# A change to a kernel

A Trainium2 kernel in raw Bass. Each change is traced through the code before it is run; then its result is given, and at the end why.

## The inputs

From the reference program:

~~~python
kernel_name = 'mk_conv_seq_d4_conv_nhwc768_r2_fec910'
~~~

The reference program's inputs, by name, type and shape:

~~~text
x: float32 [2, 64, 64, 384]
L0_conv_w1: float32 [2, 8, 48, 48]
L0_conv_b1: float32 [2, 8, 48]
L0_conv_w2: float32 [2, 8, 48, 48]
L0_conv_b2: float32 [2, 8, 48]
L1_conv_w1: float32 [2, 8, 48, 48]
L1_conv_b1: float32 [2, 8, 48]
L1_conv_w2: float32 [2, 8, 48, 48]
L1_conv_b2: float32 [2, 8, 48]
L2_conv_w1: float32 [8, 48, 48, 2]
L2_conv_b1: float32 [8, 48, 2]
L2_conv_w2: float32 [8, 48, 48, 2]
L2_conv_b2: float32 [8, 48, 2]
L3_conv_w1: float32 [2, 8, 48, 48]
L3_conv_b1: float32 [2, 8, 48]
L3_conv_w2: float32 [2, 8, 48, 48]
L3_conv_b2: float32 [2, 8, 48]
~~~

## The kernel

This version passes the check below. Parts that the changes do not touch are left out, as marked.

~~~python
import numpy as np
B, H, W, C = 2, 64, 64, 384
NB = 8
BS = C // NB
P = 128
NT = C // P
HP = H // 2
KW = W // 2 + 1
Q = 64
TOK = H * W
MODES = KW * H
BANK = 512
UNIT = 2 * BANK
UNITS = 4
HALF = 64
ROWS = HALF + BS
PAIRS = NB // 2
LAMBDA = 0.01
S1_BANK = 3
S1_UNITS = -(-HP // (2 * S1_BANK))
T1_UNITS = -(-KW // 2)
GROUPS = [7, 7, 7, 6, 6]
STEPS = PAIRS * len(GROUPS)
STEP_COLS = 2 * H * max(GROUPS)
INV_UNITS = 4
HP_UNIT = HP // INV_UNITS
ITEMS = 2 * len(GROUPS)
A_SLOTS = 7
C_SLOTS, R_SLOTS = 9, 4
L3_LAG = 2
G_SLOTS, SPLIT_SLOTS, OUT_SLOTS = 6, 3, 4
PREP_OPERANDS, PREP_STEPS = 6, 18
def step_of(n):
    q = n // PAIRS
    return q, n % PAIRS, sum(GROUPS[:q]), GROUPS[q]
def inverse_banks(u):
    return 2 * u + 1, (2 * u + 2) % (2 * INV_UNITS)
def bank_modes(m):
    return [0, KW - 1, 1, 2, 3] if m == 0 else list(range(4 * m, 4 * m + 4))
def order():
    o = []
    for i in range(B):
        o += [("S1", i, u, t) for u in range(S1_UNITS) for t in range(NT)]
        if i == 0:
            o += [("PR",)]
        o += [("T1", i, v) for v in range(T1_UNITS)]
        for n in range(STEPS + 4):
            if n < STEPS:
                o += [("S2", i, n)]
            if n >= 4:
                o += [("TA", i, n - 4)]
            if 0 <= n - 1 < STEPS:
                o += [("S3", i, n - 1)]
            if 0 <= n - 2 < STEPS:
                o += [("S4", i, n - 2)]
        o += inverse_order(i)
    o += [("CF", 0, h) for h in range(2)]
    for z in range(ITEMS + 2):
        if z < ITEMS:
            o += [("H1", z, 0), ("H1", z, 1)]
        if z >= 2:
            o += [("CI", z - 2, 0)]
        if z < ITEMS:
            if z + 1 < ITEMS:
                o += [("CF", z + 1, 0)]
            o += [("H2", z, 0), ("H1", z, 2), ("H1", z, 3)]
            if z + 1 < ITEMS:
                o += [("CF", z + 1, 1)]
        if z >= 2:
            o += [("CI", z - 2, 1)]
        if z < ITEMS:
            o += [("H2", z, 1)]
    for i in range(B):
        for n in range(STEPS + L3_LAG + 1):
            if n < STEPS:
                o += [("3L2", i, n)]
            if 0 <= n - L3_LAG < STEPS:
                o += [("3L3", i, n - L3_LAG)]
            if n < STEPS:
                o += [("4L2", i, n)]
            if 0 <= n - L3_LAG < STEPS:
                o += [("4L3", i, n - L3_LAG)]
            if 0 <= n - L3_LAG - 1 < STEPS:
                o += [("TC", i, n - L3_LAG - 1)]
        o += last_inverse_order(i)
    return o
def inverse_order(i):
    def s(stage, t):
        return [(stage, i, t, u) for u in range(INV_UNITS)]
    def interleaved(t):
        return [key for pair in zip(s("6A", t), s("2A", t + 1)) for key in pair]
    return s("5A", 0) + s("5A", 1) + s("2A", 0) + s("5A", 2) + interleaved(0) + interleaved(1) + s("6A", 2)
def last_inverse_order(i):
    o = [("5C", i, t, u) for t in range(2) for u in range(INV_UNITS)]
    for n in range(NT * INV_UNITS + 2):
        if n < NT * INV_UNITS:
            o += [("2C", i, n // INV_UNITS, n % INV_UNITS)]
        if n >= 2:
            o += [("6C", i, (n - 2) // INV_UNITS, (n - 2) % INV_UNITS)]
        if n == INV_UNITS - 1:
            o += [("5C", i, 2, u) for u in range(INV_UNITS)]
    return o
class Plan:
    VECTOR = {"PR", "TA", "2C"}
    SCALAR = {"S2", "S3", "H1", "3L2", "3L3", "TC"}
    def __init__(self):
        self.order = order()
        self.unit = {key: n for n, key in enumerate(self.order)}
        self.vec, self.act, v, a = {}, {}, 0, 0
        for key in self.order:
            lone = key[0] == "T1" and key[2] == T1_UNITS - 1 or key[0] == "CI" and key[2] == 1
            if key[0] not in self.SCALAR and not (key[0] == "S1" and key[2] == S1_UNITS - 1):
                v += 1
                self.vec[key] = v
            if key[0] not in self.VECTOR and not lone:
                a += 1
                self.act[key] = a
def constants():
    def cos(a, n):
        return np.cos(2 * np.pi * (a % n) / n).round(17) + 0.0
    def sin(a, n):
        a = a % n
        s = np.sin(2 * np.pi * a / n)
        return np.where((2 * a) % n == 0, 0.0, s)
# ... lines 125 to 160 left out
    parts = {"identity": np.eye(P), "dft_w": dft_w, "dft_h": dft_h, "inv_h": inv_h, "inv_h_flip": inv_h_flip,
             "inv_w": inv_w, "inv_w_flip": inv_w_flip}
    parts = {n: a.reshape(P, -1).astype(np.float32) for n, a in parts.items()}
# ... lines 164 to 167 left out
def build(nc, x, consts, fwd_c_dram, inv_c_dram, conv_w3, conv_w4, conv_bias, l1_w3, l1_bias, l1_q, l1_e, l1_t,
# ... lines 169 to 174 left out
    ALU = mybir.AluOpType
    ACT = mybir.ActivationFunctionType
    plan = Plan()
    ctx = ExitStack()
    with ctx:
        def sb(name, n):
            return ctx.enter_context(nc.sbuf_tensor(name, [P, n], F32))
        def sem(name):
            return ctx.enter_context(nc.semaphore(name))
        def dram(name, shape):
            return nc.dram_tensor(name, shape, F32, kind="Internal").ap()
# ... lines 186 to 188 left out
        update = dram("update", (B, C + 1, MODES))
# ... lines 190 to 192 left out
        RX = sb("RX", NT * HP * P)
        ra_at = nc.sbuf_base
        RA = sb("RA", (A_SLOTS + 4) * STEP_COLS)
        rb_at = nc.sbuf_base
        RB = sb("RB", KW * PAIRS * ROWS)
        RD = sb("RD", KW * C)
        RW = sb("RW", W3 + W4 + NB)
        const = sb("const", consts.shape[1])
        inv_w_parts = ctx.enter_context(nc.sbuf_tensor("inv_w_parts", [P, 2, P], F32R))
        folds = sb("folds", 2 * H)
        small = sb("small", 2 + NB)
        def cst(name):
            at, n = const_at[name]
            return const[:, at:at + n]
# ... lines 207 to 209 left out
        X = RX[:, :].rearrange("p (h c) -> p h c", c=C)
        def A(t):
            n = P * KW
            return RD[:, t * n:(t + 1) * n].rearrange("p (r k) -> p r k", k=KW)
        def padded(k):
            a = RB[:, k * PAIRS * ROWS:(k + 1) * PAIRS * ROWS]
            return bass.AP(a.tensor, a.offset, [list(a.ap[0]), [ROWS, PAIRS], [HALF, 2], [1, BS]])
        Bpair = RB[:, :].rearrange("p (k g r) -> p k g r", g=PAIRS, r=ROWS)
        D = RD[:, :].rearrange("p (k c) -> p k c", c=C)
        def E(t):
            n = P * HP
            return RB[:, t % 2 * n:(t % 2 + 1) * n].rearrange("p (r h) -> p r h", h=HP)
        def G(t, v):
            at = 2 * P * HP + (INV_UNITS * t + v) % G_SLOTS * UNIT
            return RB[:, at:at + UNIT]
        assert 2 * P * HP + G_SLOTS * UNIT <= KW * PAIRS * ROWS
        def ra(slot, cols):
            return RA[:, slot * STEP_COLS:slot * STEP_COLS + cols]
        def modes_a(i, n):
            return ra((i * STEPS + n) % A_SLOTS, 2 * H * step_of(n)[3])
        def shrunk(slot, nk):
            return ra(A_SLOTS + slot, 2 * H * nk)
        def hidden(slot):
            return ra(A_SLOTS + 2 + slot, STEP_COLS)
        def modes_c(i, n):
            at = (i * STEPS + n + 6) % C_SLOTS * STEP_COLS
            return RX[:, at:at + 2 * H * step_of(n)[3]]
        def update_c(i, n):
            at = (C_SLOTS + (i * STEPS + n) % R_SLOTS) * STEP_COLS
            return RX[:, at:at + 2 * H * step_of(n)[3]]
        assert (C_SLOTS + R_SLOTS) * STEP_COLS <= NT * HP * P
        AN = [RA[:, t * MODES:(t + 1) * MODES] for t in range(NT)]
# ... lines 242 to 246 left out
        def split(t, v):
            return split_g[(INV_UNITS * t + v) % SPLIT_SLOTS]
        def out_slot(i, t, v):
            at = 2 * P * HP + ((i * NT + t) * INV_UNITS + v) % OUT_SLOTS * UNIT
            return RB[:, at:at + UNIT]
# ... lines 252 to 257 left out
        N = STEP_COLS // 2
        def y(q, s):
            at = (q % 2 * 4 + s) * NT * N
            return RX[:, at:at + NT * N].rearrange("p (t n) -> p t n", t=NT)[:, :, 0:H * GROUPS[q]]
        def in_region(region, at, sizes):
            views = []
            for n in sizes:
                views.append(region[:, at:at + n])
                at += n
            return views
# ... lines 268 to 274 left out
        def by_pair(a):
            return a.rearrange("p (g n) -> p g n", n=N)
# ... lines 277 to 279 left out
        s_of = [by_pair(a) for a in in_region(RB, 2 * PAIRS * N, [PAIRS * N] * 2)]
        s_sum = [by_pair(a) for a in in_region(RB, 2 * P * HP, [PAIRS * N] * 2)]
# ... lines 282 to 290 left out
        psum = ctx.enter_context(nc.psum_tensor("psum", [P, UNITS * UNIT], F32))
        def unit(key):
            at = plan.unit[key] % UNITS * UNIT
            return psum[:, at:at + UNIT]
        def banks(key):
            return unit(key).rearrange("p (a n) -> p a n", a=2)
        filled = sem("filled")
        vec_emptied = sem("vec_emptied")
# ... lines 299 to 314 left out
        y_loaded = [sem(f"y_loaded{s}") for s in range(2)]
        y_summed = sem("y_summed")
        y_joined = sem("y_joined")
        an_loaded = [sem(f"an_loaded{s}") for s in range(2)]
        s_joined = sem("s_joined")
# ... lines 320 to 326 left out
        def wait_filled(eng, key):
            eng.wait_ge(filled, plan.unit[key] + 1)
        def wait_emptied(eng, key):
            if key in plan.vec:
                eng.wait_ge(vec_emptied, plan.vec[key])
            if key in plan.act:
                eng.wait_ge(act_emptied, plan.act[key])
        def a_stores(i, n):
            s = i * STEPS + n
            return sum(32 + 16 * (m % STEPS % PAIRS == 0) for m in range(s % A_SLOTS, s + 1, A_SLOTS))
        def wait_modes_stored(eng, i, n):
            eng.wait_ge(modes_stored[(i * STEPS + n) % A_SLOTS], a_stores(i, n))
        def wait_all_modes_stored(eng, i):
            for n in range(STEPS - A_SLOTS, STEPS):
                wait_modes_stored(eng, i, n)
        def updates_a(i, n):
            return i * STEPS + n + 1
# ... lines 344 to 362 left out
        def wait_updated_c(eng, *key):
            eng.wait_ge(updated, c_count[key])
        def edge_of(n):
            q, _, k0, nk = step_of(n)
            return 0 if q == 0 else nk - 1 if q == len(GROUPS) - 1 else None
        block = ctx.enter_context(nc.Block())
        @block.sync
        def _(sp):
            sp.dma_start(const[:, :], consts).then_inc(consts_loaded, 16)
            def load_x(i, u):
                h = slice(2 * S1_BANK * u, min(HP, 2 * S1_BANK * (u + 1)))
                sp.dma_start(X[:, h], x[i].rearrange("(h p) c -> p h c", p=P)[:, h]).then_inc(x_loaded[u], 16)
# ... lines 375 to 379 left out
            def mirror(i, q):
                nk, k0 = GROUPS[q], sum(GROUPS[:q])
                for g in range(PAIRS):
                    wait_modes_stored(sp, i, q * PAIRS + g)
                dst = mirrored[i, :, k0 * H:(k0 + nk) * H].rearrange("c (k h) -> k c h", h=H)
                sp.dma_start(dst, spectrum[i, C:0:-1, k0:k0 + nk, 1].rearrange("c k h -> k c h")
                             ).then_inc(mirrored_stored[q], 16)
            def load_y(q):
                nk, k0 = GROUPS[q], sum(GROUPS[:q])
                sp.wait_ge(mirrored_stored[q], 16 * B)
                for i in range(B):
                    for t in range(NT):
                        sp.dma_start(y(q, 2 * i)[:, t].rearrange("p (k h) -> p k h", h=H),
                                     spectrum[i, t * P:(t + 1) * P, k0:k0 + nk, 0]).then_inc(y_loaded[q % 2], 16)
                    sp.dma_start(y(q, 2 * i + 1), mirrored[i, :, k0 * H:(k0 + nk) * H].rearrange("(t p) n -> p t n", p=P)
                                 ).then_inc(y_loaded[q % 2], 16)
            def load_an(z):
                q, b = z // 2, z % 2
                n0, n = sum(GROUPS[:q]) * H, GROUPS[q] * H
                src = flipped[b].rearrange("(g s c) n -> s c g n", s=2, c=BS)
                for s in range(2):
                    sp.dma_start(an[b][s * HALF:s * HALF + BS, :, 0:n], src[s, :, :, n0:n0 + n]
                                 ).then_inc(an_loaded[b], 16)
            def load_conv(n):
                a = conv_at[n]
                sp.dma_start(a[:, 0:W3], conv_w3[n]).then_inc(conv_loaded[n], 16)
                sp.dma_start(a[0:ROWS, W3:W3 + W4], conv_w4[n]).then_inc(conv_loaded[n], 16)
                sp.dma_start(a[0:ROWS, W3 + W4:], conv_bias[n]).then_inc(conv_loaded[n], 16)
# ... lines 408 to 426 left out
            for z in range(ITEMS - 2):
                wait_filled(sp, ("H1", z, PAIRS - 1))
                load_an(z + 2)
                if z % 2 == 1 and z // 2 + 2 < len(GROUPS):
                    load_y(z // 2 + 2)
            def load_step(i, n):
                q, g, k0, nk = step_of(n)
                s = i * STEPS + n
                if s == 3:
                    wait_filled(sp, ("CF", ITEMS - 1, 1))
                if s >= C_SLOTS:
                    wait_filled(sp, ("TC", (s - C_SLOTS) // STEPS, (s - C_SLOTS) % STEPS))
                dst = modes_c(i, n).rearrange("p (k a h) -> p k a h", a=2, h=H)
                for b in range(2):
# ... lines 441 to 448 left out
                for b in range(2):
# ... lines 450 to 453 left out
                    sp.dma_start(dst[rows, 1], update_mirrored[i, c0:c0 + BS, n0:n0 + cols]
                                 ).then_inc(update_loaded[s % R_SLOTS], 16)
            wait_filled(sp, ("CF", 7, 1))
            for i in range(B):
                for n in range(STEPS):
# ... lines 459 to 506 left out
        def _(pe):
            def take(key):
                at = plan.unit[key]
                if at >= UNITS:
                    wait_emptied(pe, plan.order[at - UNITS])
                return unit(key)
            def s1(i, u, t):
                key = ("S1", i, u, t)
                if t == 0:
                    pe.wait_ge(x_loaded[u], 16 * (i + 1))
                bank = take(key)
                n = 4 * KW
                for k in range(min(2 * S1_BANK, HP - 2 * S1_BANK * u)):
                    at = k // S1_BANK * BANK + k % S1_BANK * n
                    mm = nc.tensor.matmul(bank[:, at:at + n], X[:, 2 * S1_BANK * u + k, t * P:(t + 1) * P], dft_w,
                                          start=True, stop=True)
                mm.then_inc(filled, 1)
            def prep_product():
                bank = take(("PR",))
                pe.wait_ge(prep_step, PREP_OPERANDS)
                for b in range(NB):
                    mm = nc.tensor.matmul(bank[0:ROWS, b * BS:(b + 1) * BS], prep["q"][0:BS, b * ROWS:(b + 1) * ROWS],
                                          prep["e"][0:BS, b * BS:(b + 1) * BS], start=True, stop=True)
                mm.then_inc(filled, 1)
            def t1(i, v):
                key = ("T1", i, v)
                if v == 0:
                    for t in range(NT):
                        for u in (S1_UNITS - 2, S1_UNITS - 1):
                            wait_emptied(pe, ("S1", i, u, t))
                bank = take(key)
                for k in range(2 * v, min(2 * v + 2, KW)):
                    for t in range(NT):
                        at = (k % 2) * BANK + t * P
                        mm = nc.tensor.transpose(bank[:, at:at + P], A(t)[:, :, k], identity)
                mm.then_inc(filled, 1)
            def s2(i, n):
                key = ("S2", i, n)
                q, g, k0, nk = step_of(n)
                bank = take(key)
                if g == 0:
                    last = (k0 + nk - 1) // 2
                    for v in (last - 1, last):
                        wait_emptied(pe, ("T1", i, v))
                for k in range(nk):
                    mm = nc.tensor.matmul(bank[0:ROWS, k * P:(k + 1) * P], Bpair[:, k0 + k, g], dft_h,
                                          start=True, stop=True)
                mm.then_inc(filled, 1)
            def mix_first(key, layer, n, src):
                _, g, _, nk = step_of(n)
                bank = take(key)
                src = src.rearrange("p (k a h) -> p k a h", a=2, h=H)
                for a in range(2):
                    for b in range(2):
                        rows = slice(b * HALF, b * HALF + BS)
                        dst = bank[0:ROWS, b * BANK:b * BANK + nk * H].rearrange("p (k h) -> p k h", h=H)
                        mm = nc.tensor.matmul(dst, w3[layer][rows, a, g], src[rows, :, a], start=a == 0, stop=a == 1)
                mm.then_inc(filled, 1)
            def mix_second(key, layer, n, slot, first):
                _, g, _, nk = step_of(n)
                bank = take(key)
                wait_emptied(pe, first)
                for a in range(2):
                    for b in range(2):
                        mm = nc.tensor.matmul(bank[b * HALF:(b + 1) * HALF, a * BANK:a * BANK + nk * H],
                                              w4[layer][0:ROWS, g, b, a],
                                              hidden(slot)[0:ROWS, b * N:b * N + nk * H],
                                              start=True, stop=True)
                mm.then_inc(filled, 1)
            def turn(key, n, src):
                nk = step_of(n)[3]
                bank = take(key)
                for k in range(nk):
                    mm = nc.tensor.transpose(bank[:, k * P:k * P + ROWS], src[0:ROWS, k * P:(k + 1) * P],
                                             identity[0:ROWS, 0:ROWS])
                mm.then_inc(filled, 1)
            def s5(key, matrix, turned):
                _, i, t, u = key
                if t == 0:
                    modes = [k for m in inverse_banks(u) for k in bank_modes(m)]
                    n = max(n for n in range(STEPS) if step_of(n)[1] == PAIRS - 1 and step_of(n)[2] <= max(modes))
                    wait_emptied(pe, (turned, i, n))
                bank = take(key)
                for half, m in enumerate(inverse_banks(u)):
# ... lines 591 to 597 left out
            def t2(key, s5_stage):
                _, i, t, v = key
                if v == 0:
                    for u in range(INV_UNITS):
                        wait_emptied(pe, (s5_stage, i, t, u))
                bank = take(key)
                for k in range(HP_UNIT):
                    mm = nc.tensor.transpose(bank[:, k * P:(k + 1) * P], E(t)[:, :, v * HP_UNIT + k], identity)
                mm.then_inc(filled, 1)
            def s6a(key):
                _, i, t, v = key
                bank = take(key)
                wait_emptied(pe, ("2A", i, t, v))
                n = 2 * KW
                for k in range(HP_UNIT):
                    at = k // (HP_UNIT // 2) * BANK + k % (HP_UNIT // 2) * n
                    mm = nc.tensor.matmul(bank[:, at:at + n], G(t, v)[:, k * P:(k + 1) * P], inv_w_flip,
                                          start=True, stop=True)
                mm.then_inc(filled, 1)
            def s6c(key):
                _, i, t, v = key
                bank = take(key)
                wait_emptied(pe, ("2C", i, t, v))
                for half in range(2):
                    cols = slice(half * BANK, (half + 1) * BANK)
                    for n, (matrix, g) in enumerate(((0, 0), (1, 0), (0, 1))):
                        mm = nc.tensor.matmul(bank[:, cols], inv_w_parts[:, matrix], split(t, v)[g][:, cols],
                                              start=n == 0, stop=n == 2)
                mm.then_inc(filled, 1)
            def cf(z, h):
                key, q, b = ("CF", z, h), z // 2, z % 2
                n = GROUPS[q] * H
                bank = take(key)
                pe.wait_ge(y_joined, 2 * q + b + 1)
                for half in range(2):
                    for t in range(NT):
                        mm = nc.tensor.matmul(bank[0:ROWS, half * BANK:half * BANK + n], fwd_c_view[:, t, 2 * h + half],
                                              y(q, 1 + 2 * b)[:, t], start=t == 0, stop=t == NT - 1)
                mm.then_inc(filled, 1)
            def h1(z, g):
                key, q, b = ("H1", z, g), z // 2, z % 2
                n = GROUPS[q] * H
                if g == 0:
                    pe.wait_ge(an_loaded[b], 32 * (q + 1))
                wait_emptied(pe, ("CF", z, g // 2))
                bank = take(key)
                for s, src in enumerate((kf[b], an[b])):
                    for r in range(2):
                        rows = slice(r * HALF, r * HALF + BS)
                        mm = nc.tensor.matmul(bank[0:ROWS, r * BANK:r * BANK + n], v3_view[rows, s, g],
                                              src[rows, g, 0:n], start=s == 0, stop=s == 1)
                mm.then_inc(filled, 1)
            def h2(z, h):
                key, q = ("H2", z, h), z // 2
                n = GROUPS[q] * H
                wait_emptied(pe, ("H1", z, 2 * h + 1))
                bank = take(key)
                for half in range(2):
                    for r in range(2):
                        mm = nc.tensor.matmul(bank[r * HALF:(r + 1) * HALF, half * BANK:half * BANK + n],
                                              v4_view[0:ROWS, 2 * (2 * h + half) + r],
                                              hidden(half)[0:ROWS, r * N:r * N + n], start=True, stop=True)
                mm.then_inc(filled, 1)
            def ci(z, h):
                key, q, b = ("CI", z, h), z // 2, z % 2
                n = GROUPS[q] * H
                bank = take(key)
                pe.wait_ge(s_joined, 2 * q + b + 1)
                for half, t in enumerate(((0, 1), (2,))[h]):
                    for g in range(PAIRS):
                        mm = nc.tensor.matmul(bank[:, half * BANK:half * BANK + n],
                                              inv_c_view[0:ROWS, g, t * P:(t + 1) * P], s_sum[b][0:ROWS, g, 0:n],
                                              start=g == 0, stop=g == PAIRS - 1)
                mm.then_inc(filled, 1)
            pe.wait_ge(consts_loaded, 16)
            pe.wait_ge(pads_zeroed, PAIRS)
            for key in plan.order:
                stage = key[0]
                if stage == "S1":
                    s1(*key[1:])
                elif stage == "PR":
                    prep_product()
                elif stage == "T1":
                    t1(*key[1:])
                elif stage == "S2":
                    s2(*key[1:])
                elif stage == "S3":
                    _, i, n = key
                    wait_emptied(pe, ("S2", i, n))
                    if i == 0 and n == 0:
                        pe.wait_ge(conv_signed, 3)
                    mix_first(key, 0, n, modes_a(i, n))
                elif stage == "S4":
                    _, i, n = key
                    mix_second(key, 0, n, n % 2, ("S3", i, n))
                elif stage == "TA":
                    _, i, n = key
                    pe.wait_ge(updated, updates_a(i, n))
                    turn(key, n, modes_a(i, n))
                elif stage == "5A":
                    s5(key, cst("inv_h_flip"), "TA")
                elif stage == "2A":
                    t2(key, "5A")
                elif stage == "6A":
                    s6a(key)
                elif stage == "CF":
                    if key == ("CF", 0, 0):
                        pe.wait_ge(mix_loaded, 64)
                    cf(*key[1:])
                elif stage == "H1":
                    h1(*key[1:])
                elif stage == "H2":
                    h2(*key[1:])
                elif stage == "CI":
                    ci(*key[1:])
                elif stage == "3L2":
                    _, i, n = key
                    if i == 0 and n == 0:
                        pe.wait_ge(conv_signed, 7)
                    wait_updated_c(pe, "J", i, n)
                    mix_first(key, 1, n, modes_c(i, n))
                elif stage == "4L2":
                    _, i, n = key
                    mix_second(key, 1, n, 0, ("3L2", i, n))
                elif stage == "3L3":
                    _, i, n = key
                    wait_updated_c(pe, "L2", i, n)
                    mix_first(key, 2, n, modes_c(i, n))
                elif stage == "4L3":
                    _, i, n = key
                    mix_second(key, 2, n, 1, ("3L3", i, n))
                elif stage == "TC":
                    _, i, n = key
                    wait_updated_c(pe, "L3", i, n)
                    turn(key, n, modes_c(i, n))
                elif stage == "5C":
                    s5(key, cst("inv_h"), "TC")
                elif stage == "2C":
                    t2(key, "5C")
                elif stage == "6C":
                    if key == ("6C", 0, 0, 0):
                        pe.wait_ge(consts_split, 2)
                    s6c(key)
        def s1_views(key, half):
            _, i, u, t = key
            h0 = 2 * S1_BANK * u + half * S1_BANK
            nh = min(S1_BANK, HP - h0)
            dst = A(t).rearrange("p (a h) k -> p h a k", h=HP)[:, h0:h0 + nh]
            src = banks(key)[:, half, 0:nh * 4 * KW].rearrange("p (h a k) -> p h a k", a=4, k=KW)
            return dst, src
        def t1_views(key, half):
            k = 2 * key[2] + half
            return padded(k), banks(key)[:, half, 0:C].rearrange("p (g b c) -> p g b c", b=2, c=BS)
        def turn_views(key):
            _, i, n = key
            _, g, k0, nk = step_of(n)
            src = unit(key)[:, 0:nk * P].rearrange("p (k b c) -> p k b c", b=2, c=HALF)[:, :, :, 0:BS]
            dst = D[:, k0:k0 + nk, 2 * g * BS:2 * (g + 1) * BS].rearrange("p k (b c) -> p k b c", b=2)
            return dst, src
        def s5_views(key, half):
            _, i, t, u = key
            m = inverse_banks(u)[half]
            dst = E(t).rearrange("p (j q) h -> p q j h", j=2)[:, 8 * m:8 * m + 8]
            return dst, banks(key)[:, half].rearrange("p (q j h) -> p q j h", j=2, h=HP)
        def s6a_views(key, half):
            _, i, t, v = key
            n = HP_UNIT
            h0 = 2 * HP_UNIT * v + half * n
            dst = AN[t].rearrange("p (w h) -> p w h", h=H)[:, :, h0:h0 + n]
            return dst, banks(key)[:, half, 0:n * KW].rearrange("p (h w) -> p w h", w=KW)
        def o_views(key, n, slot):
            nk = step_of(n)[3]
            dst = shrunk(slot, nk)[0:ROWS].rearrange("p (a n) -> p a n", a=2)
            return dst, banks(key)[0:ROWS, :, 0:nk * H]
        @block.scalar
        def _(act):
            def copy(dst, src):
                return nc.scalar.activation(dst, src, ACT.Copy)
            def load(name, n, src):
                parts, n_rows, cols = src.shape
                at = {"v0": 0, "q0": 4 * PAIRS * BS + V3, "e0": 4 * PAIRS * BS + V3 + 3 * NB * ROWS,
                      "t0": 4 * PAIRS * BS + V3 + 3 * NB * ROWS + 4 * NB * BS}[name]
                dst = RA[0:n_rows, at:at + parts * cols]
                act.dma_start(dst.rearrange("p (a c) -> p a c", c=cols), src.rearrange("a p c -> p a c")
                              ).then_inc(prep_loaded, 16)
            def first(key, layer, n, slot):
                _, g, _, nk = step_of(n)
                wait_filled(act, key)
                for b in range(2):
                    done = nc.scalar.activation(hidden(slot)[0:ROWS, b * N:b * N + nk * H],
                                                banks(key)[0:ROWS, b, 0:nk * H], ACT.Relu,
                                                bias=bias[layer][0:ROWS, 2 * g + b:2 * g + b + 1],
                                                scale=64.0 if layer == 0 else 1.0)
                done.then_inc(act_emptied, 1)
            def above(key, n, slot):
                dst, src = o_views(key, n, slot)
                wait_filled(act, key)
                nc.scalar.activation(dst, src, ACT.Relu, bias=minus_lambda_l0 if key[0] == "S4" else minus_lambda
                                     ).then_inc(act_emptied, 1)
# ... lines 797 to 805 left out
            for key in plan.order:
# ... lines 807 to 866 left out
                elif stage == "H2":
# ... lines 868 to 870 left out
                    if z > 0:
                        act.wait_ge(vec_emptied, plan.vec["H2", z - 1, h])
                    elif h == 0:
                        act.wait_ge(flipped_stored[NT - 1], 16 * B)
# ... lines 875 to 917 left out
        def _(vec):
            def copy(dst, src):
                return nc.vector.tensor_copy(dst, src)
            folds_done = fold_added = updates = 0
            steps = 0
            def fold(re, im):
                nonlocal folds_done
                if folds_done > 0:
                    vec.wait_ge(updated, fold_added)
                zr, zi = folds[0:ROWS, 0:H], folds[0:ROWS, H:2 * H]
                nc.vector.tensor_tensor(zr[:, 1:H], re[:, 1:H], re[:, H - 1:0:-1], ALU.add)
                nc.vector.tensor_tensor(zi[:, 1:H], im[:, 1:H], im[:, H - 1:0:-1], ALU.subtract)
                nc.vector.tensor_scalar(zr[:, 0:1], re[:, 0:1], 2.0, None, ALU.mult)
                nc.vector.memset(zi[:, 0:1], 0.0).then_inc(folded, 1)
                folds_done += 1
            def add_to(modes, n, src, edge, edge_scale):
# ... lines 934 to 936 left out
                src = src[0:ROWS].rearrange("p (a k h) -> p a k h", a=2, h=H)
                k = slice(1, nk) if edge == 0 else slice(0, nk - 1) if edge is not None else slice(0, nk)
                if edge is not None:
                    fold(src[:, 0, edge], src[:, 1, edge])
                last = nc.vector.tensor_tensor(m[:, :, k], m[:, :, k], src[:, :, k], ALU.add)
                if edge is not None:
                    vec.wait_ge(folded, folds_done)
                    last = nc.vector.scalar_tensor_tensor(
                        out=m[:, :, edge], in0=folds[0:ROWS].rearrange("p (a h) -> p a h", a=2), scalar=edge_scale,
                        in1=m[:, :, edge], op0=ALU.mult, op1=ALU.add)
                updates += 1
                if edge is not None:
                    fold_added = updates
                last.then_inc(updated, 1)
            def shrink(key, n, slot):
                dst, src = o_views(key, n, slot)
                vec.wait_ge(act_emptied, plan.act[key])
                nc.vector.scalar_tensor_tensor(out=dst, in0=src, scalar=LAMBDA / 64 if key[0] == "S4" else LAMBDA, in1=dst, op0=ALU.add, op1=ALU.min
                                               ).then_inc(vec_emptied, 1)
            def join(i, n):
                s = i * STEPS + n
                vec.wait_ge(modes_loaded[s % C_SLOTS], 32 * (s // C_SLOTS + 1))
                vec.wait_ge(update_loaded[s % R_SLOTS], 64 * (s // R_SLOTS + 1))
                add_to(modes_c(i, n), n, update_c(i, n), edge_of(n), 1.0)
            def step(ins):
                nonlocal steps
                steps += 1
                ins.then_inc(prep_step, 1)
            def after_steps():
                vec.wait_ge(prep_step, steps)
            def blocks(name, r, n=P):
                return prep[name][0:n].rearrange("p (b r) -> p b r", r=r)
            def prepare_operands():
                vec.wait_ge(prep_loaded, 64)
                q0, q1, q = (blocks(n, ROWS, BS) for n in ("q0", "q1", "q"))
                step(nc.vector.tensor_tensor(q[:, :, 0:HALF], q0[:, :, 0:HALF], q1[:, :, 0:HALF], ALU.add))
                step(nc.vector.tensor_tensor(q[:, :, HALF:], q0[:, :, HALF:], q1[:, :, HALF:], ALU.subtract))
                step(nc.vector.tensor_tensor(prep["e"][0:BS], prep["e0"][0:BS], prep["e1"][0:BS], ALU.subtract))
                after_steps()
                step(nc.vector.tensor_scalar(q[:, :, 0:BS], q[:, :, 0:BS], 0.5, None, ALU.mult))
                step(nc.vector.tensor_scalar(q[:, :, HALF:], q[:, :, HALF:], 0.5, None, ALU.mult))
                step(nc.vector.scalar_tensor_tensor(out=prep["e"][0:BS], in0=prep["e"][0:BS], scalar=0.5,
                                                    in1=prep["d"][0:BS], op0=ALU.mult, op1=ALU.add))
                assert steps == PREP_OPERANDS
                step(nc.vector.memset(prep["w4"][0:ROWS], 0.0))
                step(nc.vector.memset(prep["v"], 0.0))
                step(nc.vector.tensor_tensor(prep["vs"], prep["v0"], prep["v1"], ALU.add))
                step(nc.vector.tensor_tensor(prep["vd"], prep["v0"], prep["v1"], ALU.subtract))
                step(nc.vector.tensor_tensor(prep["t0"][0:ROWS], prep["t0"][0:ROWS], prep["t1"][0:ROWS], ALU.add))
                after_steps()
                v = prep["v"].rearrange("p (s g r) -> p s g r", s=2, r=ROWS)
                vs, vd = (blocks(n, BS) for n in ("vs", "vd"))
                for s, lo, part in ((0, 0, vs), (0, HALF, vd), (1, 0, vd), (1, HALF, vs)):
                    step(nc.vector.tensor_scalar(v[:, s, :, lo:lo + BS], part, 0.5, None, ALU.mult))
                step(nc.vector.tensor_scalar(prep["t0"][HALF:ROWS], prep["t0"][HALF:ROWS], 0.5, None, ALU.mult))
            def finish_prep(key):
                wait_filled(vec, key)
                after_steps()
                w4_new = blocks("w4", HALF, ROWS)[:, :, 0:BS]
                nc.vector.tensor_copy(w4_new, unit(key)[0:ROWS, 0:NB * BS].rearrange("p (b c) -> p b c", c=BS)
                                      ).then_inc(vec_emptied, 1)
                vec.wait_ge(vec_emptied, plan.vec[key])
                step(nc.vector.tensor_tensor(w4_new, w4_new, blocks("t0", BS, ROWS), ALU.add))
                step(nc.vector.memset(folds[:, :], 0.0))
                assert steps == PREP_STEPS
            def sign(layer):
                vec.wait_ge(conv_loaded[layer], 64 if layer == 0 else 48)
                part = w3[layer][:, 1, :, 0:BS]
                nc.vector.tensor_scalar(part, part, -1.0, None, ALU.mult).then_inc(conv_signed, 1)
                if layer == 0:
                    whole = conv_at[0][0:ROWS, W3:W3 + W4]
                    nc.vector.tensor_scalar(whole, whole, 1 / 64, None, ALU.mult).then_inc(conv_signed, 1)
                    vec.wait_ge(conv_signed, 2)
                part = w4[layer][HALF:ROWS, :, :, 0]
                nc.vector.tensor_scalar(part, part, -1.0, None, ALU.mult).then_inc(conv_signed, 1)
            def sum_planes(q):
                vec.wait_ge(y_loaded[q % 2], 16 * 2 * (NT + 1) * (q // 2 + 1))
                for i in range(B):
                    nc.vector.tensor_tensor(y(q, 2 * i), y(q, 2 * i), y(q, 2 * i + 1), ALU.add).then_inc(y_summed, 1)
                vec.wait_ge(y_summed, B * (q + 1))
                nc.vector.tensor_tensor(y(q, 1), y(q, 0), y(q, 2), ALU.add).then_inc(y_joined, 1)
                nc.vector.tensor_tensor(y(q, 3), y(q, 0), y(q, 2), ALU.subtract).then_inc(y_joined, 1)
            nc.vector.memset(small[:, 0:1], -LAMBDA).then_inc(lambda_set, 1)
            nc.vector.memset(small[:, 1:2], -LAMBDA / 64).then_inc(lambda_set, 1)
            vec.wait_ge(consts_loaded, 16)
            copy(inv_w_parts[:, 0], cst("inv_w")).then_inc(consts_split, 1)
            vec.wait_ge(consts_split, 1)
            nc.vector.tensor_tensor(inv_w_parts[:, 1], cst("inv_w"), inv_w_parts[:, 0], ALU.subtract
                                    ).then_inc(consts_split, 1)
            for key in plan.order:
                stage = key[0]
                if key not in plan.vec:
                    continue
                if stage == "S1":
                    wait_filled(vec, key)
                    copy(*s1_views(key, 1)).then_inc(vec_emptied, 1)
                    if key == ("S1", 0, 1, NT - 1):
                        prepare_operands()
                        sign(0)
                elif stage == "PR":
                    finish_prep(key)
                elif stage == "T1":
                    wait_filled(vec, key)
                    half = 0 if key[2] == T1_UNITS - 1 else 1
                    copy(*t1_views(key, half)).then_inc(vec_emptied, 1)
                elif stage == "S4":
                    _, i, n = key
                    shrink(key, n, n % 2)
                    vec.wait_ge(vec_emptied, plan.vec[key])
                    add_to(modes_a(i, n), n, shrunk(n % 2, step_of(n)[3]), edge_of(n), 0.5)
                elif stage == "TA":
                    wait_filled(vec, key)
                    copy(*turn_views(key)).then_inc(vec_emptied, 1)
                elif stage in ("5A", "5C"):
                    wait_filled(vec, key)
                    copy(*s5_views(key, 1)).then_inc(vec_emptied, 1)
                elif stage == "2A":
                    _, i, t, v = key
                    wait_filled(vec, key)
                    copy(G(t, v)[:, BANK:], unit(key)[:, BANK:]).then_inc(vec_emptied, 1)
                elif stage == "6A":
                    if key[2:] == (0, 0):
                        wait_all_modes_stored(vec, key[1])
                    wait_filled(vec, key)
                    copy(*s6a_views(key, 1)).then_inc(vec_emptied, 1)
                elif stage == "CF":
                    _, z, h = key
                    n = GROUPS[z // 2] * H
                    if z == 0 and h == 0:
                        sum_planes(0)
                    wait_filled(vec, key)
                    copy(kf[z % 2][0:ROWS, 2 * h + 1, 0:n], banks(key)[0:ROWS, 1, 0:n]).then_inc(vec_emptied, 1)
                elif stage == "H2":
                    _, z, h = key
                    q, b = z // 2, z % 2
                    n = GROUPS[q] * H
                    src = banks(key)[0:ROWS, :, 0:n]
                    r = shrunk(h, GROUPS[q])[0:ROWS].rearrange("p (a n) -> p a n", a=2)
                    if b == 0 and h == 0 and q > 0:
                        vec.wait_ge(s_joined, 2 * q)
                    vec.wait_ge(act_emptied, plan.act[key])
                    nc.vector.scalar_tensor_tensor(out=s_of[b][0:ROWS, 2 * h:2 * h + 2, 0:n], in0=src, scalar=LAMBDA,
                                                   in1=r, op0=ALU.add, op1=ALU.min).then_inc(vec_emptied, 1)
                    if b == 1 and h == 1:
                        vec.wait_ge(vec_emptied, plan.vec[key])
                        parts = [s[0:ROWS, :, 0:n] for s in s_of]
                        for d, op in enumerate((ALU.add, ALU.subtract)):
                            nc.vector.tensor_tensor(s_sum[d][0:ROWS, :, 0:n], parts[0], parts[1], op
                                                    ).then_inc(s_joined, 1)
                        if q == 0:
                            sign(1)
                            sign(2)
                    if b == 0 and h == 0 and q + 1 < len(GROUPS):
                        sum_planes(q + 1)
                elif stage == "CI":
                    _, z, h = key
                    q, b = z // 2, z % 2
                    n = GROUPS[q] * H
                    if q > 0:
                        vec.wait_ge(result_stored[b], 32 * q)
                    wait_filled(vec, key)
                    src = banks(key)[:, 1, 0:n] if h == 0 else unit(key)[:, 0:n]
                    copy(result[b][:, 1 + h, 0:n], src).then_inc(vec_emptied, 1)
                elif stage == "4L2":
                    _, i, n = key
                    if n == 0:
                        join(i, 0)
                        join(i, 1)
                    shrink(key, n, 0)
                    if n + 2 < STEPS:
                        join(i, n + 2)
                    vec.wait_ge(vec_emptied, plan.vec[key])
                    add_to(modes_c(i, n), n, shrunk(0, step_of(n)[3]), edge_of(n), 0.5)
                elif stage == "4L3":
                    _, i, n = key
                    shrink(key, n, 1)
                    vec.wait_ge(vec_emptied, plan.vec[key])
                    add_to(modes_c(i, n), n, shrunk(1, step_of(n)[3]), None, None)
                elif stage == "2C":
                    _, i, t, v = key
                    vec.wait_ge(high_written, (i * NT + t) * INV_UNITS + v + 1)
                    high, low = split(t, v)
                    nc.vector.tensor_tensor(low[:, :], unit(key), high[:, :], ALU.subtract).then_inc(vec_emptied, 1)
                elif stage == "6C":
                    _, i, t, v = key
# ... lines 1122 to 1124 left out
                    wait_filled(vec, key)
                    copy(out_slot(i, t, v)[:, BANK:], unit(key)[:, BANK:]).then_inc(vec_emptied, 1)
def lay_out_conv(w1, b1, w2, b2):
    w3 = np.zeros((2, HALF, 2, PAIRS, ROWS), np.float32)
# ... lines 1129 to 1160 left out
def kernel(x, **weights):
# ... lines 1162 to 1170 left out
    parts, fwd_c, inv_c = constants()
# ... lines 1172 to 1191 left out
    ins = [nc.dram_tensor(n, a.shape, mybir.dt.float32, kind="ExternalInput").ap() for n, a in arrays.items()]
    out = nc.dram_tensor("out", (B, TOK, C), mybir.dt.float32, kind="ExternalOutput").ap()
# ... lines 1194 to 1197 left out
~~~

## The check

Each version is built for the chip and then run in the instruction-level simulator with its race detector on. The run must end, and the outputs must be finite and agree with the reference within bounds. A version can fail by a data race, a semaphore race, a deadlock, NaN or inf, wrong values, a read of memory that it has not written, or a refusal by the build. The simulator fills memory that was never written with NaN and refuses most reads of bytes that still belong to an earlier tile.

## Change 1, to the kernel above

~~~diff
--- before.py
+++ after.py
@@ -37,6 +37,9 @@
     return 2 * u + 1, (2 * u + 2) % (2 * INV_UNITS)
 def bank_modes(m):
     return [0, KW - 1, 1, 2, 3] if m == 0 else list(range(4 * m, 4 * m + 4))
+def ahead(o, key, of):
+    o.remove(key)
+    o.insert(o.index(of), key)
 def order():
     o = []
     for i in range(B):
@@ -54,16 +57,20 @@
             if 0 <= n - 2 < STEPS:
                 o += [("S4", i, n - 2)]
         o += inverse_order(i)
+        ahead(o, ("5A", i, 0, 0), ("TA", i, STEPS - 2))
+        ahead(o, ("5A", i, 0, 1), ("TA", i, STEPS - 1))
     o += [("CF", 0, h) for h in range(2)]
     for z in range(ITEMS + 2):
         if z < ITEMS:
             o += [("H1", z, 0), ("H1", z, 1)]
+        if z < ITEMS:
+            if z + 1 < ITEMS:
+                o += [("CF", z + 1, 0)]
+            o += [("H2", z, 0)]
         if z >= 2:
             o += [("CI", z - 2, 0)]
         if z < ITEMS:
-            if z + 1 < ITEMS:
-                o += [("CF", z + 1, 0)]
-            o += [("H2", z, 0), ("H1", z, 2), ("H1", z, 3)]
+            o += [("H1", z, 2), ("H1", z, 3)]
             if z + 1 < ITEMS:
                 o += [("CF", z + 1, 1)]
         if z >= 2:
@@ -83,6 +90,8 @@
             if 0 <= n - L3_LAG - 1 < STEPS:
                 o += [("TC", i, n - L3_LAG - 1)]
         o += last_inverse_order(i)
+        ahead(o, ("5C", i, 0, 0), ("TC", i, STEPS - 2))
+        ahead(o, ("5C", i, 0, 1), ("TC", i, STEPS - 1))
     return o
 def inverse_order(i):
     def s(stage, t):
@@ -662,7 +671,7 @@
                 key, q, b = ("CI", z, h), z // 2, z % 2
                 n = GROUPS[q] * H
                 bank = take(key)
-                pe.wait_ge(s_joined, 2 * q + b + 1)
+                pe.wait_ge(s_joined, 3 * q + b + 2)
                 for half, t in enumerate(((0, 1), (2,))[h]):
                     for g in range(PAIRS):
                         mm = nc.tensor.matmul(bank[:, half * BANK:half * BANK + n],
@@ -1009,13 +1018,18 @@
                     vec.wait_ge(conv_signed, 2)
                 part = w4[layer][HALF:ROWS, :, :, 0]
                 nc.vector.tensor_scalar(part, part, -1.0, None, ALU.mult).then_inc(conv_signed, 1)
+            def sum_plane(q, i):
+                vec.wait_ge(y_loaded[q % 2], 16 * 2 * (NT + 1) * (q // 2 + 1))
+                nc.vector.tensor_tensor(y(q, 2 * i), y(q, 2 * i), y(q, 2 * i + 1), ALU.add).then_inc(y_summed, 1)
+            def join_planes(q, d):
+                vec.wait_ge(y_summed, B * (q + 1))
+                nc.vector.tensor_tensor(y(q, 1 + 2 * d), y(q, 0), y(q, 2), (ALU.add, ALU.subtract)[d]
+                                        ).then_inc(y_joined, 1)
             def sum_planes(q):
-                vec.wait_ge(y_loaded[q % 2], 16 * 2 * (NT + 1) * (q // 2 + 1))
                 for i in range(B):
-                    nc.vector.tensor_tensor(y(q, 2 * i), y(q, 2 * i), y(q, 2 * i + 1), ALU.add).then_inc(y_summed, 1)
-                vec.wait_ge(y_summed, B * (q + 1))
-                nc.vector.tensor_tensor(y(q, 1), y(q, 0), y(q, 2), ALU.add).then_inc(y_joined, 1)
-                nc.vector.tensor_tensor(y(q, 3), y(q, 0), y(q, 2), ALU.subtract).then_inc(y_joined, 1)
+                    sum_plane(q, i)
+                for d in range(B):
+                    join_planes(q, d)
             nc.vector.memset(small[:, 0:1], -LAMBDA).then_inc(lambda_set, 1)
             nc.vector.memset(small[:, 1:2], -LAMBDA / 64).then_inc(lambda_set, 1)
             vec.wait_ge(consts_loaded, 16)
@@ -1059,11 +1073,17 @@
                         wait_all_modes_stored(vec, key[1])
                     wait_filled(vec, key)
                     copy(*s6a_views(key, 1)).then_inc(vec_emptied, 1)
+                    if key == ("6A", 1, 1, 0):
+                        sum_plane(0, 0)
+                    elif key == ("6A", 1, 1, 2):
+                        sum_plane(0, 1)
+                    elif key == ("6A", 1, 1, 3):
+                        join_planes(0, 0)
+                    elif key == ("6A", 1, 2, 0):
+                        join_planes(0, 1)
                 elif stage == "CF":
                     _, z, h = key
                     n = GROUPS[z // 2] * H
-                    if z == 0 and h == 0:
-                        sum_planes(0)
                     wait_filled(vec, key)
                     copy(kf[z % 2][0:ROWS, 2 * h + 1, 0:n], banks(key)[0:ROWS, 1, 0:n]).then_inc(vec_emptied, 1)
                 elif stage == "H2":
@@ -1073,16 +1093,18 @@
                     src = banks(key)[0:ROWS, :, 0:n]
                     r = shrunk(h, GROUPS[q])[0:ROWS].rearrange("p (a n) -> p a n", a=2)
                     if b == 0 and h == 0 and q > 0:
-                        vec.wait_ge(s_joined, 2 * q)
+                        vec.wait_ge(s_joined, 3 * q)
                     vec.wait_ge(act_emptied, plan.act[key])
                     nc.vector.scalar_tensor_tensor(out=s_of[b][0:ROWS, 2 * h:2 * h + 2, 0:n], in0=src, scalar=LAMBDA,
                                                    in1=r, op0=ALU.add, op1=ALU.min).then_inc(vec_emptied, 1)
+                    if b == 1:
+                        vec.wait_ge(vec_emptied, plan.vec[key])
+                        part = slice(2 * h, 2 * h + 2)
+                        nc.vector.tensor_tensor(s_sum[0][0:ROWS, part, 0:n], s_of[0][0:ROWS, part, 0:n],
+                                                s_of[1][0:ROWS, part, 0:n], ALU.add).then_inc(s_joined, 1)
                     if b == 1 and h == 1:
-                        vec.wait_ge(vec_emptied, plan.vec[key])
-                        parts = [s[0:ROWS, :, 0:n] for s in s_of]
-                        for d, op in enumerate((ALU.add, ALU.subtract)):
-                            nc.vector.tensor_tensor(s_sum[d][0:ROWS, :, 0:n], parts[0], parts[1], op
-                                                    ).then_inc(s_joined, 1)
+                        nc.vector.tensor_tensor(s_sum[1][0:ROWS, :, 0:n], s_of[0][0:ROWS, :, 0:n],
+                                                s_of[1][0:ROWS, :, 0:n], ALU.subtract).then_inc(s_joined, 1)
                         if q == 0:
                             sign(1)
                             sign(2)
~~~

### Trace

1. The hunks, in order.
- `ahead` is a new list helper.
- In `order()`, `("5A", i, 0, 0)` and `("5A", i, 0, 1)` go before `TA` 18 and `TA` 19. In the mix loop, `CF(z+1,0)` and `H2(z,0)` go before `CI(z-2,0)`. `5C` (0,0) and (0,1) go before `TC` 18 and 19. PSUM unit numbers and the `vec`/`act` counts follow.
- The wait in `ci` becomes `3 * q + b + 2`.
- `sum_planes` is split into `sum_plane` and `join_planes` (RX, `y_summed`, `y_joined`).
- The q = 0 parts move from `CF(0,0)` to after four `6A` keys of image 1.
- In `H2`, the wait becomes `3 * q`. The sum into `s_sum[0]` is made in two halves, and the difference stays at h = 1. `s_joined` rises by three per q.

2. `ahead`. Each key is in the list once when the helper runs, because the tuple carries i and the call follows the append of image i. STEPS = 20. The A loop ends n=21: TA17, S4(19); n=22: TA18; n=23: TA19. After the change the tail is TA17, S4(19), 5A(0,0), TA18, 5A(0,1), TA19, 5A(0,2). `Plan` numbers units and counts from this list, so PSUM reuse still goes through `take`, which waits for the key four places earlier.

3. Does a moved `5A` read modes of D not yet written? For u=0, `inverse_banks` gives (1, 2), modes 4 to 11. The group starts are 0, 7, 14, 21, 27. The largest start not above 11 is 7, so n = 7. For u=1 the banks are (3, 4), modes 12 to 19, start 14, n = 11. PE therefore waits for TA 7 and TA 11, both well ahead of the new place. TA 18 and 19 write modes 27 to 32, disjoint from these reads. Units 2 and 3 need n = 19 and remain after TA19. The read is closed by `wait_emptied(pe, (turned, i, n))`.

4. Does the early `5A` copy overwrite something live? E(0) is RB[0:4096], over the padded pairs that S2 reads. S2(19) is at n=19, earlier on PE. The Trainium skill (TensorE page) states that matmuls complete in program order, so `wait_filled(vec, key)` for 5A covers S2's reads. The T1 writes there were read by those S2 matmuls. The S1 copies of the next image into RD still come after every 5A.

5. The `5C` move. The C loop ends n=21: 3L3(19), 4L3(19), TC18; n=22: TC19. With the moves it is 4L3(19), 5C(0,0), TC18, 5C(0,1), TC19. PE waits for TC 7 and TC 11, counted in `plan.act`. For i=1, E(0) was last read by 2C(0,2,v), earlier on PE. For i=0, `s_of[0]` at RB 3584 overlaps E(0) at 3584 to 4095. Its readers, the sum and difference, raise `s_joined` before CI(9,*), and 5C fills after CI. The vector order of J, L2 and L3 additions does not move, although the body that builds `c_count` is left out.

6. Mix order. One middle trip on PE is H1(z,0), H1(z,1), CF(z+1,0), H2(z,0), CI(z-2,0), H1(z,2), H1(z,3), CF(z+1,1), CI(z-2,1), H2(z,1). Could PE wait in a circle? H2(z,0) waits for H1(z,1) emptied, which only needs ScalarE. CF(z+1,0) takes the unit of CI(z-3,1), drained by VectorE without needing a later key. H1(z,2) follows H2(z,0), so a drain into a `hidden` slot still follows its reader. `shrunk(h)` is guarded by `plan.vec["H2", z - 1, h]`. At z=10 and 11 only CI remains.

7. `sum_planes(q + 1)` now runs before CI(2q-2,0) on VectorE. `load_y(q+1)` is issued after H1(2q-1,3) is filled, one trip earlier, so that wait is met. `load_y` for q=2 follows H1(1,3), after CF(1,1), the last reader of y(0).

8. `s_joined` values. For q=0: H2(1,0) raises to 1, H2(1,1) to 2 (second half of the sum) and 3 (difference). CI(0,*) waits 2 and CI(1,*) waits 3. For q=4: 12 before, 14 for CI(8), 15 for CI(9). The `3 * q` wait before H2(2q,0) equals all earlier joins. All increments come from VectorE in order. The values fit. Any `s_joined` wait in left-out lines cannot be checked.

9. Is `s_sum[0]` overwritten too early? It is now first written at H2(2q+1,0). Its readers CI(2q-2,0) and CI(2q-2,1) are both in trip 2q, and VectorE has drained both. `s_sum[1]` is read by CI(2q-1,*) in trip 2q+1, and is written at H2(2q+1,1), after CI(2q-1,1). This also closes.

10. Same-engine read-after-write: the VectorE page says its flush does not make this safe. The b=1 sum reads `s_of[1]` just written, and `vec.wait_ge(vec_emptied, plan.vec[key])` stands before it for both h. `s_of[0]` is older in the same count. The difference at h=1 follows the same wait. It writes `s_sum[1]`, disjoint from `s_sum[0]`, and reads only. `s_of[0]` is rewritten after `3 * q`.

11. Early sums of plane 0. Each `sum_plane(0, i)` waits y_loaded[0] ≥ 16·2·4 = 128. `load_y(0)` issues 2·(3+1) = 8 DMAs, 128 exactly, and the next load on that semaphore is q=2, after H1(1,3). The sums write y(0,0) and y(0,2), bytes the DMA itself has landed in. Any old owner of RX must be gone by then. Joins wait y_summed ≥ 2, then write y(0,1) and y(0,3), whose reads as inputs are in those sums. PE waits y_joined 1 and 2. All four trigger keys, 6A(1,1,0), (1,1,2), (1,1,3) and (1,2,0), are in the order and in `plan.vec`, in that order. Each part therefore runs once.

12. Can the early wait on y_loaded block? `load_y(0)` needs mirrored_stored[0] = 32, which depends on the modes of image 1. VectorE has already waited for their last stores at 6A(1,0,0). The place of `load_y(0)` in the sync queue is in left-out lines. If that queue waited for a key later than about 2A(1,2,1) first, a cycle would form. The printed lines show no such wait, so this remains open without evidence of a fault.

13. Operand legality: the half sum uses three SBUF operands starting at partition 0, shapes [112, 2, n], fp32. No new instruction reads two PSUM inputs, and no buffer grows.

14. Weighing: no fault follows from the printed lines. The riskiest access is the early half write of `s_sum[0]`, closed by CI(2q-2,1) lying a trip before and drained. The chief residue is the unseen position of `load_y(0)` against the hoisted wait. The forecast is that the version passes.

Verdict before the run: it passes the check (chance of passing: 87 in 100).

### Result

The version passed the check. It also gave the right result on a Trainium2 chip.

## Why change 1 passed

A near version failed with a data race:

~~~text
RaceCondition: Single-core race (core 0)
WRITE(RB) without proper synchronization with prior op READ(RB) which is PE instruction #1983, but this WRITE is only synchronized with PE instructions through #1978.
Prior Instruction I-3733 :  PE Matmult out=[dt.float32@psum_set+3584:[[4096, 128], [1, 448]]] in=[dt.float32@RB_set+9984:[[14784, 112], [1, 448]], dt.float32@RD_set+1472:[[12672, 112], [1, 128]]] start_tensor_calc=True stop_tensor_calc=False tile_size=(128, 128) tile_position=(0, 0) 
[cut]
~~~

From that version to this one:

~~~diff
--- before.py
+++ after.py
@@ -672,5 +672,5 @@
                 n = GROUPS[q] * H
                 bank = take(key)
-                pe.wait_ge(s_joined, 4 * q + b + 3)
+                pe.wait_ge(s_joined, 3 * q + b + 2)
                 for half, t in enumerate(((0, 1), (2,))[h]):
                     for g in range(PAIRS):
@@ -1094,5 +1094,5 @@
                     r = shrunk(h, GROUPS[q])[0:ROWS].rearrange("p (a n) -> p a n", a=2)
                     if b == 0 and h == 0 and q > 0:
-                        vec.wait_ge(s_joined, 4 * q)
+                        vec.wait_ge(s_joined, 3 * q)
                     vec.wait_ge(act_emptied, plan.act[key])
                     nc.vector.scalar_tensor_tensor(out=s_of[b][0:ROWS, 2 * h:2 * h + 2, 0:n], in0=src, scalar=LAMBDA,
@@ -1100,9 +1100,11 @@
                     if b == 1:
                         vec.wait_ge(vec_emptied, plan.vec[key])
-                        parts = [s[0:ROWS, 2 * h:2 * h + 2, 0:n] for s in s_of]
-                        for d, op in enumerate((ALU.add, ALU.subtract)):
-                            nc.vector.tensor_tensor(s_sum[d][0:ROWS, 2 * h:2 * h + 2, 0:n], parts[0], parts[1], op
-                                                    ).then_inc(s_joined, 1)
-                        if q == 0 and h == 1:
+                        part = slice(2 * h, 2 * h + 2)
+                        nc.vector.tensor_tensor(s_sum[0][0:ROWS, part, 0:n], s_of[0][0:ROWS, part, 0:n],
+                                                s_of[1][0:ROWS, part, 0:n], ALU.add).then_inc(s_joined, 1)
+                    if b == 1 and h == 1:
+                        nc.vector.tensor_tensor(s_sum[1][0:ROWS, :, 0:n], s_of[0][0:ROWS, :, 0:n],
+                                                s_of[1][0:ROWS, :, 0:n], ALU.subtract).then_inc(s_joined, 1)
+                        if q == 0:
                             sign(1)
                             sign(2)
~~~

The easiest place to break is `s_sum`, because `H2(z, 0)` now precedes `CI(z-2, 0)` on PE. In trip z = 2q+1 that CI reads `s_sum[1]`. The change writes `s_sum[1]` only at `if b == 1 and h == 1:`. Before that, `vec.wait_ge(act_emptied, plan.act[key])` implies that `H2(z, 1)` was filled. The order list puts it after both halves of `CI(z-2)`, and the TensorE page says matmuls complete in program order. `s_sum[0]` may be half-written at h = 0, since its readers `CI(2q-2, *)` belong to trip 2q.

The near version wrote the first half of both `s_sum[0]` and `s_sum[1]` at h = 0. Its message names a read at `RB_set+9984`, which is 8192 + 4·448, the start of `s_sum[1]`. Output column 3584 is the second bank of its unit, so the reader is an odd item's `CI(., 0)`, t = 1, g = 0. If the write is synchronized through the last matmul of `H2(z, 0)`, #1978, four matmuls of CI's first half follow, and #1983 is the first of its second half. That fits exactly. The write is likely the h = 0 subtract for item 3 against `CI(1, 0)`; the message does not name the item. The deciding rule, that a write must be ordered after PE's earlier read of those bytes, comes from the message; the missing order from the code.

The trace in hindsight. The forecast was right. Step 9 decided it: it separates `s_sum[0]`, read in trip 2q, from `s_sum[1]`, read in trip 2q+1 and written only at h = 1. Step 14 named the `s_sum[0]` half write as riskiest; the near run shows that the sharper edge was the `s_sum[1]` timing. One bound is off: step 12, "later than about 2A(1,2,1)". With VectorE held after `6A(1,1,0)` is drained, PE can still fill `6A(1,1,2)`, whose unit is that drained one. The pass settles step 12's doubt over the left-out place of `load_y(0)`, as well as step 8's doubt over unseen `s_joined` waits.

To carry over. When a PE order change moves a producer's trigger ahead of a reader of the older item, check each alternating buffer separately: find which trip reads it, and whether the key whose fill gates the overwrite comes after that reader on PE.
